# Context projections for the first attention's queries and keys computed from float32r hi/lo parts, with the new parts placed in memory of existing buffers

A Trainium2 kernel in raw Bass, reviewed for correctness before it was run.

## The reference

~~~python
import numpy as np
import jax
import jax.numpy as jnp
def _softmax(x, axis=-1):
    return jax.nn.softmax(x, axis=axis)
def _gelu(x):
    return jax.nn.gelu(x, approximate=True)
def _silu(x):
    return jax.nn.silu(x)
def _sigmoid(x):
    return jax.nn.sigmoid(x)
def _layernorm(x, axis=-1, eps=1e-05):
    m = jnp.mean(x, axis=axis, keepdims=True)
    v = jnp.var(x, axis=axis, keepdims=True)
    return (x - m) / jnp.sqrt(v + eps)
def _scatter_add(tgt, idx, src, axis=0):
    return tgt.at[idx].add(src)
def _segment_sum(src, seg, n):
    return jax.ops.segment_sum(src, seg, n)
kernel_name = 'mk_xattn_ffn_d2_seqx_r4_c0152f'
def setup_inputs(seed: int=0):
    np.random.seed(seed)
    _w = jnp.asarray
    def _rec_inputs():
        import jax
        import jax.numpy as jnp
        _rk = jax.random.key(seed)
        x = 7.22e-05 + 1 * jax.random.normal(jax.random.fold_in(_rk, 1), (32, 128, 1024), jnp.float32)
        _lenS = 128 - jax.random.randint(jax.random.fold_in(_rk, 7), (32,), 0, max(1, 128 // 4) + 1, jnp.int32)
        _lenS2 = 128 - jax.random.randint(jax.random.fold_in(_rk, 8), (32,), 0, max(1, 128 // 4) + 1, jnp.int32)
        _ctx_4096P = jax.random.normal(jax.random.fold_in(_rk, 11), (32, 16, 1024), jnp.float32)
        _ctx_4096c = jax.random.dirichlet(jax.random.fold_in(_rk, 511), 0.3 * jnp.ones((16,), jnp.float32), (32, 128))
        _ctx_4096t = jnp.einsum('bsk,bkd->bsd', _ctx_4096c, _ctx_4096P)
        _ctx_4096t = _ctx_4096t * jax.lax.rsqrt(jnp.mean(jnp.square(_ctx_4096t)) + 1e-12) * 0.953939
        ctx_4096 = 4.13588e-05 + 0.999923 * (_ctx_4096t + 0.3 * jax.random.normal(jax.random.fold_in(_rk, 611), (32, 128, 1024), jnp.float32))
        return (x, ctx_4096)
    x, ctx_4096 = _rec_inputs()
    def _L0_xattn_setup():
        import jax, jax.numpy as jnp
        import numpy as np
        B, C, T = (4, 128, 1024)
        DQK = 64
        key = jax.random.key(seed)
        ks = jax.random.split(key, 8)
        s = 1.0 / np.sqrt(C)
        return {'x': jax.random.normal(ks[0], (B, C, T), dtype=jnp.float32), 'init': jax.random.normal(ks[1], (B, C, T), dtype=jnp.float32), 'Wq': jax.random.normal(ks[2], (DQK, C), dtype=jnp.float32) * s, 'bq': jax.random.normal(ks[3], (DQK,), dtype=jnp.float32) * s, 'Wk': jax.random.normal(ks[4], (DQK, C), dtype=jnp.float32) * s, 'bk': jax.random.normal(ks[5], (DQK,), dtype=jnp.float32) * s, 'Wv': jax.random.normal(ks[6], (C, C), dtype=jnp.float32) * s, 'bv': jax.random.normal(ks[7], (C,), dtype=jnp.float32) * s}
    _L0_xattn_all = _L0_xattn_setup()
    _L0_xattn_in = {k: v for k, v in _L0_xattn_all.items() if k in ('Wq', 'bq', 'Wk', 'bk', 'Wv', 'bv')}
    del _L0_xattn_all
    def _L0_ffn_setup():
        import jax, jax.numpy as jnp
        import numpy as np
        @jax.custom_vjp
        def ste_sign(w):
            return jnp.sign(w)
        def _ste_fwd(w):
            return (jnp.sign(w), w)
        def _ste_bwd(w, g):
            mask = ((w > -1) & (w < 1)).astype(g.dtype)
            return (g * mask,)
        ste_sign.defvjp(_ste_fwd, _ste_bwd)
        key = jax.random.key(seed)
        k = jax.random.split(key, 6)
        B, S, H, O, E = (4, 512, 1024, 1024, 8)
        return {'x': jax.random.normal(k[0], (B, S, H), dtype=jnp.float32), 'weight': jax.random.normal(k[1], (O, H), dtype=jnp.float32) * 0.02, 'bias': jax.random.normal(k[2], (O,), dtype=jnp.float32) * 0.02, 'gate_w': jax.random.normal(k[3], (E, H), dtype=jnp.float32) * 0.02, 'in_channel_scale': jax.random.normal(k[4], (E, H), dtype=jnp.float32), 'out_channel_scale': jax.random.normal(k[5], (E, O), dtype=jnp.float32)}
    _L0_ffn_all = _L0_ffn_setup()
    _L0_ffn_in = {k: v for k, v in _L0_ffn_all.items() if k in ('weight', 'bias', 'gate_w', 'in_channel_scale', 'out_channel_scale')}
    del _L0_ffn_all
    def _L1_xattn_setup():
        import jax, jax.numpy as jnp
        import numpy as np
        TEXT_DIM = 1024
        FEATURE_DIM = 1024
        def _xavier_uniform(key, shape):
            fan_in, fan_out = (shape[1], shape[0])
            limit = float(np.sqrt(6.0 / (fan_in + fan_out)))
            return jax.random.uniform(key, shape, jnp.float32, -limit, limit)
        key = jax.random.key(seed)
        k1, k2, k3, k4 = jax.random.split(key, 4)
        text = jax.random.normal(k1, (8, 512, TEXT_DIM), jnp.float32)
        features = jax.random.normal(k2, (8, 144, FEATURE_DIM), jnp.float32)
        Wq = _xavier_uniform(k3, (FEATURE_DIM, TEXT_DIM))
        bq = jnp.zeros((FEATURE_DIM,), jnp.float32)
        Wk = _xavier_uniform(k4, (FEATURE_DIM, FEATURE_DIM))
        bk = jnp.zeros((FEATURE_DIM,), jnp.float32)
        return {'text': text, 'features': features, 'Wq': Wq, 'bq': bq, 'Wk': Wk, 'bk': bk}
    _L1_xattn_all = _L1_xattn_setup()
    _L1_xattn_in = {k: v for k, v in _L1_xattn_all.items() if k in ('Wq', 'bq', 'Wk', 'bk')}
    del _L1_xattn_all
    def _L1_ffn_setup():
        import jax, jax.numpy as jnp
        import numpy as np
        ALPHA = 32
        R = 16
        SCALING = ALPHA / R
        key = jax.random.key(seed)
        k1, k2, k3, k4 = jax.random.split(key, 4)
        B_, S, D = (4, 512, 1024)
        H, r, O = (8, R, 1024)
        x = jax.random.normal(k1, (B_, S, D), dtype=jnp.float32)
        A = jax.random.normal(k2, (H, r, D), dtype=jnp.float32) * 0.02
        Bm = jax.random.normal(k3, (H, O, r), dtype=jnp.float32) * 0.02
        Wr = jax.random.normal(k4, (H, D), dtype=jnp.float32) * 0.02
        br = jnp.zeros((H,), dtype=jnp.float32)
        return {'x': x, 'A': A, 'B': Bm, 'Wr': Wr, 'br': br}
    _L1_ffn_all = _L1_ffn_setup()
    _L1_ffn_in = {k: v for k, v in _L1_ffn_all.items() if k in ('A', 'B', 'Wr', 'br')}
    del _L1_ffn_all
    return {'x': x, 'ctx_4096': ctx_4096, 'L0_xattn_Wq': _L0_xattn_in['Wq'], 'L0_xattn_bq': _L0_xattn_in['bq'], 'L0_xattn_Wk': _L0_xattn_in['Wk'], 'L0_xattn_bk': _L0_xattn_in['bk'], 'L0_xattn_Wv': _L0_xattn_in['Wv'], 'L0_xattn_bv': _L0_xattn_in['bv'], 'L0_ffn_weight': _L0_ffn_in['weight'], 'L0_ffn_bias': _L0_ffn_in['bias'], 'L0_ffn_gate_w': _L0_ffn_in['gate_w'], 'L0_ffn_in_channel_scale': _L0_ffn_in['in_channel_scale'], 'L0_ffn_out_channel_scale': _L0_ffn_in['out_channel_scale'], 'L1_xattn_Wq': _L1_xattn_in['Wq'], 'L1_xattn_bq': _L1_xattn_in['bq'], 'L1_xattn_Wk': _L1_xattn_in['Wk'], 'L1_xattn_bk': _L1_xattn_in['bk'], 'L1_ffn_A': _L1_ffn_in['A'], 'L1_ffn_B': _L1_ffn_in['B'], 'L1_ffn_Wr': _L1_ffn_in['Wr'], 'L1_ffn_br': _L1_ffn_in['br']}
def reference(x, ctx_4096, L0_xattn_Wq, L0_xattn_bq, L0_xattn_Wk, L0_xattn_bk, L0_xattn_Wv, L0_xattn_bv, L0_ffn_weight, L0_ffn_bias, L0_ffn_gate_w, L0_ffn_in_channel_scale, L0_ffn_out_channel_scale, L1_xattn_Wq, L1_xattn_bq, L1_xattn_Wk, L1_xattn_bk, L1_ffn_A, L1_ffn_B, L1_ffn_Wr, L1_ffn_br):
    import jax
    import jax.numpy as jnp
    def _L0_xattn_ref(x, init, Wq, bq, Wk, bk, Wv, bv):
        import jax, jax.numpy as jnp
        import numpy as np
        B, C, T = (4, 128, 1024)
        DQK = 64
        q = jnp.einsum('dc,bct->btd', Wq, init) + bq
        k = jnp.einsum('dc,bct->bdt', Wk, init) + bk[None, :, None]
        R = jnp.einsum('btd,bds->bts', q, k)
        attention = jax.nn.softmax(R, axis=-1)
        v = jnp.einsum('oc,bct->bto', Wv, x) + bv
        out = jnp.einsum('bts,bsc->bct', attention, v)
        return out
    def _L0_ffn_ref(x, weight, bias, gate_w, in_channel_scale, out_channel_scale):
        import jax, jax.numpy as jnp
        import numpy as np
        @jax.custom_vjp
        def ste_sign(w):
            return jnp.sign(w)
        def _ste_fwd(w):
            return (jnp.sign(w), w)
        def _ste_bwd(w, g):
            mask = ((w > -1) & (w < 1)).astype(g.dtype)
            return (g * mask,)
        ste_sign.defvjp(_ste_fwd, _ste_bwd)
        B, S, H = x.shape
        xf = x.reshape(-1, H)
        router_logits = xf @ gate_w.T
        routing = jax.nn.softmax(router_logits.astype(jnp.float32), axis=1).astype(x.dtype)
        in_scale = routing @ in_channel_scale
        out_scale = routing @ out_channel_scale
        wb = ste_sign(weight)
        out = xf * in_scale @ wb.T * out_scale + bias
        return out.reshape(B, S, -1)
    def _L1_xattn_ref(text, features, Wq, bq, Wk, bk):
        import jax, jax.numpy as jnp
        import numpy as np
        TEXT_DIM = 1024
        FEATURE_DIM = 1024
        def _xavier_uniform(key, shape):
            fan_in, fan_out = (shape[1], shape[0])
            limit = float(np.sqrt(6.0 / (fan_in + fan_out)))
            return jax.random.uniform(key, shape, jnp.float32, -limit, limit)
        Q = jnp.einsum('btx,dx->btd', text, Wq) + bq
        K = jnp.einsum('bpx,dx->bpd', features, Wk) + bk
        scale = 1.0 / jnp.sqrt(jnp.asarray(K.shape[-1], K.dtype))
        scores = jnp.einsum('btd,bpd->btp', Q, K) * scale
        attn = jax.nn.softmax(scores, axis=-1)
        attended = jnp.einsum('btp,bpd->btd', attn, features)
        return attended
    def _L1_ffn_ref(x, A, B, Wr, br):
        import jax, jax.numpy as jnp
        import numpy as np
        ALPHA = 32
        R = 16
        SCALING = ALPHA / R
        H = A.shape[0]
        router_logits = jnp.einsum('bsd,hd->bsh', x, Wr) + br
        scores = H * jax.nn.softmax(router_logits, axis=-1)
        low = jnp.einsum('bsd,hrd->bshr', x, A)
        out = jnp.einsum('bshr,hor,bsh->bso', low, B, scores)
        return SCALING * out
    x = x + _L0_xattn_ref(_layernorm(x, axis=-1), ctx_4096, L0_xattn_Wq, L0_xattn_bq, L0_xattn_Wk, L0_xattn_bk, L0_xattn_Wv, L0_xattn_bv)
    x = x + _L0_ffn_ref(_layernorm(x, axis=-1), L0_ffn_weight, L0_ffn_bias, L0_ffn_gate_w, L0_ffn_in_channel_scale, L0_ffn_out_channel_scale)
    x = x + _L1_xattn_ref(_layernorm(x, axis=-1), ctx_4096, L1_xattn_Wq, L1_xattn_bq, L1_xattn_Wk, L1_xattn_bk)
    x = x + _L1_ffn_ref(_layernorm(x, axis=-1), L1_ffn_A, L1_ffn_B, L1_ffn_Wr, L1_ffn_br)
    return x
_drawn_inputs = setup_inputs
def setup_inputs(seed=0):
    import zlib
    import numpy as np
    out = dict(_drawn_inputs(seed))
    spreads = {'L1_xattn_bq': (0.0, 2.0), 'L1_xattn_bk': (0.0, 2.0), 'L1_ffn_br': (0.0, 2.0)}
    factors = {'L0_xattn_bk': 64.0, 'L0_xattn_bv': 3.514, 'L0_ffn_bias': 8.0}
    for name, (base, spread) in spreads.items():
        noise = np.random.default_rng([zlib.crc32(name.encode()), seed]).standard_normal(out[name].shape)
        drawn = base * np.exp(spread * noise) if base else spread * noise
        out[name] = jnp.asarray(drawn.astype(out[name].dtype))
    for name, factor in factors.items():
        out[name] = (out[name] * factor).astype(out[name].dtype)
    return out
~~~

## The kernel before

This version passed the check below.

Parts that the change does not touch are left out, as marked.

~~~python
from contextlib import ExitStack
import concourse.bass as bass
from concourse import mybir
F32 = mybir.dt.float32
F32R = mybir.dt.float32r
ALU = mybir.AluOpType
ACT = mybir.ActivationFunctionType
AX_X = mybir.AxisListType.X
P = 128
HALF = 512
EPS = 1e-5
class Steps:
    def __init__(self, sem, per):
        self.sem, self.per = sem, per
    def begin(self, b):
        self.base, self.n = b * self.per, 0
    def chain(self, engine, instruction):
        self.n += 1
        instruction.then_inc(self.sem, 1)
        engine.wait_ge(self.sem, self.base + self.n)
    def end(self):
        assert self.n == self.per, (self.n, self.per)
def build(nc, x, ctx_, wq0, bq0, wk0, bk0, wv0, bv0, w_ffn, b_ffn, gate, ics, ocs,
          wq1, bq1, wk1, bk1, a1, b1, wr1, br1, out):
    NB, S, D = x.shape
    DQK = wq0.shape[0]
    E = gate.shape[0]
    R = a1.shape[1]
    HR = E * R
    T = D // P
    SCALE1 = float(D) ** -0.5
    LORA = 2.0 * E
    TS = T // 2
    assert S == P and HR == P and 2 * DQK == P and D == 2 * HALF
    top = ExitStack()
    with top:
        def sb(name, shape, dt=F32, stack=top):
            return stack.enter_context(nc.sbuf_tensor(name, shape, dt))
        def sem(name, stack=top):
            return stack.enter_context(nc.semaphore(name))
        ident = sb("ident", [P, P])
        ones = sb("ones", [P, T])
        minus_half = sb("minus_half", [P, 1])
        wqT = sb("wqT", [P, P])
        wkT = sb("wkT", [P, P])
        wvT = sb("wvT", [P, P])
        bq_col = sb("bq_col", [P, 1])
        bk_col = sb("bk_col", [P, 1])
        bv_col = sb("bv_col", [P, 1])
        signT = sb("signT", [P, T, D], F32R)
        gateT = sb("gateT", [P, T, 2 * E])
        ics3 = sb("ics3", [96, D], F32R)
        ocs3 = sb("ocs3", [96, D], F32R)
        bias_rows = sb("bias_rows", [P, D])
        with ExitStack() as before:
            wf_first = sb("wf_first", [P, TS, D], F32, before)
        m_hi = sb("m_hi", [P, TS, D], F32R)
# ... lines 58 to 71 left out
        with ExitStack() as tmp:
# ... lines 73 to 96 left out
            bank = [tmp.enter_context(nc.psum_tensor(f"setup{i}", [P, HALF], F32)) for i in range(8)]
# ... lines 98 to 107 left out
            wk_in = [sem(f"wk_in{i}", tmp) for i in range(T)]
            filled = sem("filled", tmp)
            signed = sem("signed", tmp)
            copied = sem("copied", tmp)
            split = sem("split", tmp)
            bias_split = sem("bias_split", tmp)
            wq_hi_made = sem("wq_hi_made", tmp)
            wq_lo_made = sem("wq_lo_made", tmp)
            wk_hi_made = sem("wk_hi_made", tmp)
            wk_lo_made = sem("wk_lo_made", tmp)
            m_hi_made = sem("m_hi_made", tmp)
            b_hi_made = sem("b_hi_made", tmp)
            groups = ([("sign", i) for i in range(T)] + [("low", 0), ("low", 1), ("b", 0), ("b", 1)]
                      + [("sign", i) for i in range(T, 2 * T)])
            for k in range(T):
                groups += [("m", 2 * k), ("m", 2 * k + 1), ("bq_rows", k)]
                if k == 1:
                    groups += [("small", 0), ("gate", 0), ("bk_rows", 0), ("bk_rows", 1), ("bk_col", 0)]
            groups += [("query_bias", 0), ("query_bias", 1)]
            with nc.Block() as block:
                @block.sync
                def _(sp):
                    for i in range(4):
                        sp.dma_start(wq_nat[:, 2 * i:2 * i + 2, :],
                                     wq1[2 * i * P:(2 * i + 2) * P, :].rearrange("(t p) x -> p t x", p=P)).then_inc(wq_in[i], 16)
                    for i in range(2):
# ... lines 134 to 147 left out
                def _(act):
                    act.dma_start(a_nat[:, :, :].rearrange("p t d -> p (t d)"),
                                  a1.rearrange("h r d -> (h r) d")).then_inc(low_in, 16)
                    for h in range(E):
                        act.dma_start(b_nat[:, :, h * R:(h + 1) * R],
                                      b1[h].rearrange("(t p) r -> p t r", p=P)).then_inc(low_in, 16)
                    act.dma_start(bq1_col[:, :], bq1.rearrange("(t p) -> p t", p=P), allow_slow_non_contiguous=True).then_inc(bias_in, 16)
                    act.dma_start(bk1_col[:, :], bk1.rearrange("(t p) -> p t", p=P), allow_slow_non_contiguous=True).then_inc(bias_in, 16)
                    n_small = 0
                    for dst, src in (
# ... lines 158 to 185 left out
                def _(dve):
                    def split_keys(n):
# ... lines 188 to 190 left out
                        dve.wait_ge(wk_hi_made, n + 1)
                        nc.vector.tensor_tensor(lo, nat, wk_hi[n % 2][:, :, :].bitcast(F32), ALU.subtract).then_inc(wk_lo_made, 1)
                    nc.vector.memset(ics_f, 0.0).then_inc(zeroed, 1)
                    nc.vector.memset(ocs_f[:, :], 0.0).then_inc(zeroed, 1)
                    nc.vector.memset(bq_first[:, :, :].bitcast(F32), 0.0).then_inc(zeroed, 1)
                    nc.vector.memset(bk_first[:, :, :].bitcast(F32), 0.0).then_inc(zeroed, 1)
                    for t in range(T):
                        dve.wait_ge(wq_hi_made, t + 1)
                        nc.vector.tensor_tensor(wq_lo[:, t, :], wq_nat[:, t, :], wq_hi[:, t, :].bitcast(F32),
                                                ALU.subtract).then_inc(wq_lo_made, 1)
                    for n, (kind, i) in enumerate(groups):
                        if kind == "sign":
                            continue
                        if (kind, i) == ("m", 0):
# ... lines 205 to 210 left out
                            for parts, full in ((bq_parts, bq1_col), (bk_parts, bk1_col)):
                                nc.vector.tensor_tensor(parts[:, :, 1], full[:, :], parts[:, :, 0].bitcast(F32),
                                                        ALU.subtract).then_inc(bias_split, 1)
                        if (kind, i) == ("bq_rows", 0):
                            dve.wait_ge(scales_in, 6 * 16)
                            nc.vector.tensor_copy(ics3[:, :], ics_f).then_inc(split, 1)
                            nc.vector.tensor_copy(ocs3[:, :], ocs_f[:, :]).then_inc(split, 1)
                            dve.wait_ge(split, 2)
                            for hi, full in ((ics3, query_bias), (ocs3, ocs_f)):
                                nc.vector.tensor_tensor(hi[64:96, :], full[64:96, :], hi[64:96, :].bitcast(F32), ALU.subtract).then_inc(split, 1)
                            dve.wait_ge(split, 4)
                        dve.wait_ge(filled, n + 1)
                        s = bank[n % 8]
                        if kind == "small":
                            nc.vector.tensor_copy(wqT[:, :], s[:, 0:P])
                            nc.vector.tensor_copy(wkT[:, :], s[:, P:2 * P])
                            last = nc.vector.tensor_copy(wvT[:, :], s[:, 2 * P:3 * P])
                        elif kind == "gate":
                            nc.vector.tensor_copy(gateT[:, :, :], s[:, 0:T * 2 * E].rearrange("p (t e) -> p t e", t=T))
                            last = nc.vector.tensor_copy(
                                lowT[:, :, HR:HR + E], s[:, 0:T * 2 * E].rearrange("p (t e) -> p t e", t=T)[:, :, E:2 * E])
                        elif kind == "low":
                            last = nc.vector.tensor_copy(lowT[:, 4 * i:4 * i + 4, 0:HR],
                                                         s[:, :].rearrange("p (t e) -> p t e", t=4))
                        elif kind == "b":
                            cols = slice(i * HALF, (i + 1) * HALF)
                            nc.vector.tensor_copy(bT_hi[:, cols], s[:, :]).then_inc(b_hi_made, 1)
                            dve.wait_ge(b_hi_made, i + 1)
# ... lines 239 to 345 left out
        neg_max = sb("neg_max", [P, DQK + T])
        prob = [sb(f"prob{i}", [P, D]) for i in range(2)]
        p_hi = [sb(f"p_hi{i}", [P, D], F32R) for i in range(2)]
        p_lo = [sb(f"p_lo{i}", [P, D], F32R) for i in range(2)]
        p_sum = sb("p_sum", [P, D])
        x1 = sb("x1", [P, D])
        kw = x1
        kwT = sb("kwT", [P, T, P])
        den_inv = sb("den_inv", [P, T])
        den_rows = prob[0]
        unread = prob[1]
        res = sb("res", [P, D])
        xnT = sb("xnT", [P, T, P])
        oscale = sb("oscale", [P, D])
        c_val = sb("c_val", [P, D])
        stat = [sb(f"stat{i}", [P, 12]) for i in range(4)]
        mean_var = [sb(f"mean_var{i}", [P, 2]) for i in range(4)]
        neg_mean = [sb(f"neg_mean{i}", [P, 1]) for i in range(4)]
        var_eps = [sb(f"var_eps{i}", [P, 1]) for i in range(4)]
        rstd = [sb(f"rstd{i}", [P, 1]) for i in range(4)]
        shift = [sb(f"shift{i}", [P, 1]) for i in range(4)]
        logit = sb("logit", [P, E])
        r_max = [sb(f"r_max{i}", [P, 1]) for i in range(3)]
        r_bias = sb("r_bias", [P, 1])
        r_exp = [sb(f"r_exp{i}", [P, E]) for i in range(2)]
        r_sum = [sb(f"r_sum{i}", [P, 1]) for i in range(3)]
# ... lines 372 to 386 left out
        def psum(name, shape):
            return top.enter_context(nc.psum_tensor(name, shape, F32))
# ... lines 389 to 415 left out
        iscale_done = sem("iscale_done")
        oscale_done = sem("oscale_done")
        ffn_done = sem("ffn_done")
        sc1_done = sem("sc1_done")
        attnT_done = sem("attnT_done")
        att_done = sem("att_done")
        low_done = sem("low_done")
        lowT_done = sem("lowT_done")
        out_done = sem("out_done")
        cT_hi_ready = sem("cT_hi_ready")
        cT_lo_ready = sem("cT_lo_ready")
        cT_whole_ready = sem("cT_whole_ready")
        k_hi_ready = sem("k_hi_ready")
        q_hi_ready = sem("q_hi_ready")
        q_ready = sem("q_ready")
        k_ready = sem("k_ready")
        v_hi_ready = sem("v_hi_ready")
        v_ready = sem("v_ready")
        row_max = sem("row_max")
        kw_ready = sem("kw_ready")
        max_ready = sem("max_ready")
        exp_ready = sem("exp_ready")
        p_hi_ready = sem("p_hi_ready")
        p_lo_ready = sem("p_lo_ready")
        p_summed = sem("p_summed")
# ... lines 441 to 472 left out
        KW_UNITS = (4, 5, 7, 8, 11, 12, 13, 14, 16)
# ... lines 474 to 481 left out
        def iterations(engine, body):
            for k in range(3):
                body(k, True, k >= 1, k >= 2)
            with engine.Fori(3, NB) as k:
                body(k, True, True, True)
            body(NB, False, True, True)
            body(NB + 1, False, False, True)
        with nc.Block() as block:
            @block.sync
            def _(sp):
                def body(k, prepare, attend, chain):
                    b, a, c = k, k - 1, k - 2
                    if chain:
                        sp.wait_ge(att_done, nth(2, c - 1, 2))
                        sp.dma_start(c_val[:, :], ctx_[c]).then_inc(val_loaded, 16)
                    if prepare:
                        sp.wait_ge(ffn_done, nth(2, c, 2))
                        sp.wait_ge(k_done, nth(2, b - 1, 2))
                        sp.dma_start(c_in[:, :], ctx_[b]).then_inc(c_loaded, 16)
                        sp.wait_ge(v_done, nth(2, b - 1, 2))
                        sp.dma_start(xn[:, :], x[b]).then_inc(xn_loaded, 16)
                    if attend:
                        sp.wait_ge(kwT_done, nth(2, a, 2))
                        sp.dma_start(x1[:, :], x[a]).then_inc(x1_loaded, 16)
                    if chain:
                        sp.wait_ge(out_ready, nth(2, c, 2))
                        sp.dma_start(out[c], result[:, :]).then_inc(stored, 16)
                iterations(sp, body)
                sp.wait_ge(stored, 16 * NB)
            @block.gpsimd
            def _(pool):
                def norm_scale(i, b):
# ... lines 514 to 518 left out
                    pool_norm[i].end()
                def body(k, prepare, attend, chain):
                    b, a, c = k, k - 1, k - 2
                    if chain:
# ... lines 523 to 525 left out
                    for s in range(T):
                        if attend and s >= 1:
                            pool.wait_ge(exp_ready, nth(8, a, s + 1))
                            if s == 1:
                                pool.wait_ge(xnT_done[1], nth(2, c, 2))
                                pool.wait_ge(den_done, nth(1, a - 1, 1))
                                nc.gpsimd.tensor_tensor(p_sum[:, :], prob[0][:, :], prob[1][:, :], ALU.add).then_inc(p_summed, 1)
# ... lines 533 to 545 left out
            def _(act):
                def normalize(i, b, to, src):
                    act.wait_ge(shift_ready[i], nth(1, b, 1))
                    nc.scalar.activation(to[:, :], src[:, :], ACT.Identity, bias=shift[i][:, :],
                                         scale=rstd[i][:, :]).then_inc(normed[i], 1)
                def transposed_half(i, c):
                    act.wait_ge(xnT_done[i], nth(2, c, 1))
                    nc.scalar.activation(tile4(xnT, 0), shared[0][:, :], ACT.Identity).then_inc(xnT_a_ready[i], 1)
                def body(k, prepare, attend, chain):
                    b, a, c = k, k - 1, k - 2
                    if chain:
                        act.wait_ge(xnT_done[3], nth(2, c - 1, 2))
                        normalize(1, c, xn_1, x1)
                        act.wait_ge(low_done, nth(1, c - 1, 1))
# ... lines 560 to 571 left out
                    if chain:
                        for h in range(2):
                            act.wait_ge(y_ready, nth(2, c, h + 1))
                            act.wait_ge(ffn_done, nth(2, c - 1, 2))
                            nc.scalar.activation(tile4(y_hi, h), tile4(xnT, h), ACT.Identity).then_inc(y_hi_ready, 1)
                    if chain:
                        for h in range(2):
                            act.wait_ge(oscale_done, nth(2, c, h + 1))
                            act.wait_ge(stored, nth(16, c - 1, 16))
                            nc.scalar.activation(oscale[:, half(h)], shared[h][:, :], ACT.Identity).then_inc(oscale_ready, 1)
                    if attend:
                        act.wait_ge(kw_done, nth(2, a, 2))
                        nc.scalar.activation(kw[:, half(1)], acc[:, half(1)], ACT.Identity).then_inc(kw_ready, 1)
                    for s in range(T):
                        if chain and s == 1:
                            act.wait_ge(key_col_ready, nth(1, c, 1))
                        if attend:
                            act.wait_ge(scores_done, nth(8, a, s + 1))
                            act.wait_ge(p_lo_ready, nth(8, a, s - 1))
                            act.wait_ge(p_summed, nth(7, a, (-1, 0, 1)[s] if s < 3 else s - 2))
                            nc.scalar.activation(prob[s % 2][:, :], scores[s % 2][:, :], ACT.Exp).then_inc(exp_ready, 1)
                        if chain and s == 4:
                            act.wait_ge(y_lo_ready, nth(2, c, 2))
# ... lines 595 to 616 left out
                    if prepare:
                        for h in range(2):
                            act.wait_ge(q_done, nth(2, b, h + 1))
                            nc.scalar.activation(q_hl[:, half(h)], scores[0][:, half(h)], ACT.Identity, bias=bq_col[:, :])
                            nc.scalar.activation(q_hm[0:DQK, half(h)], scores[0][0:DQK, half(h)], ACT.Identity,
                                                 bias=bq_col[0:DQK, :]).then_inc(q_hi_ready, 1)
                    if attend:
                        for h in range(2):
                            act.wait_ge(den_turned, nth(2, a, h + 1))
                            act.wait_ge(x1_ready, nth(2, a - 1, 2))
                            nc.scalar.activation(den_rows[:, half(h)], scores[1][:, half(h)], ACT.Identity).then_inc(den_rows_ready, 1)
                    if prepare:
                        act.wait_ge(cT_done, nth(2, b, 1))
                        act.wait_ge(kw_done, nth(2, b - 1, 2))
                        nc.scalar.activation(cT_hi[:, :, :].rearrange("p t c -> p (t c)"), shared[0][:, :],
# ... lines 632 to 635 left out
                    if prepare:
                        act.wait_ge(cT_done, nth(2, b, 2))
                        nc.scalar.activation(cT_whole[:, :, :].rearrange("p t c -> p (t c)"), shared[1][:, :],
                                             ACT.Identity).then_inc(cT_whole_ready, 1)
                    if prepare:
                        for h in range(2):
                            act.wait_ge(k_done, nth(2, b, h + 1))
                            nc.scalar.activation(k_hh[:, half(h)], scores[1][:, half(h)], ACT.Identity,
                                                 bias=bk_col[:, :]).then_inc(k_hi_ready, 1)
                    if chain:
                        act.wait_ge(sc1_done, nth(1, c, 1))
                        transposed_half(3, c)
                    if prepare:
                        act.wait_ge(v_done, nth(2, b, 1))
                        act.wait_ge(pv_done, nth(8, b - 1, 8))
                        nc.scalar.activation(tile4(v_hi, 0), scores[0][:, half(0)], ACT.Identity).then_inc(v_hi_ready, 1)
                        act.wait_ge(v_done, nth(2, b, 2))
                        nc.scalar.activation(tile4(v_hi, 1), scores[0][:, half(1)], ACT.Identity).then_inc(v_hi_ready, 1)
                    if chain:
                        act.wait_ge(l_max_ready, nth(1, c, 1))
# ... lines 656 to 662 left out
            def _(dve):
# ... lines 664 to 675 left out
                def row_maximum(a, t):
                    dve.wait_ge(maxscores_done, nth(8, a, t + 1))
                    dve.wait_ge(max_turned, nth(1, a - 1, 1))
                    nc.vector.tensor_reduce(neg_max[:, DQK + t:DQK + t + 1], scores[(t + 1) % 2][:, :], AX_X, ALU.max,
                                            negate=True).then_inc(row_max, 1)
                def transposed_half(i, c):
                    dve.wait_ge(xnT_done[i], nth(2, c, 2))
                    nc.vector.tensor_copy(tile4(xnT, 1), shared[1][:, :]).then_inc(xnT_b_ready[i], 1)
                def key_remainder(b, h):
                    dve.wait_ge(k_hi_ready, nth(2, b, h + 1))
                    nc.vector.scalar_tensor_tensor(k_l1[0:DQK, half(h)], scores[1][0:DQK, half(h)], bk_col[0:DQK, :],
                                                   k_hh[0:DQK, half(h)].bitcast(F32), ALU.add,
                                                   ALU.subtract).then_inc(k_ready, 1)
                def x1_half(a, h):
                    dve.wait_ge(den_rows_ready, nth(2, a, h + 1))
# ... lines 691 to 693 left out
                def y_remainder(c, h):
                    dve.wait_ge(y_hi_ready, nth(2, c, h + 1))
                    dve.wait_ge(ffn_done, nth(2, c - 1, 2))
                    nc.vector.tensor_tensor(tile4(y_lo, h), tile4(xnT, h), tile4(y_hi, h).bitcast(F32),
                                            ALU.subtract).then_inc(y_lo_ready, 1)
                def keys_turned(a, h):
                    dve.wait_ge(sc1_done, nth(1, a - 1, 1))
                    dve.wait_ge(kwT_done, nth(2, a, 2 - h))
                    nc.vector.tensor_tensor(kwT[:, 4 * h:4 * h + 4, :], shared[h][:, :].rearrange("p (t c) -> p t c", t=4),
                                            key_bias[:, 4 * h:4 * h + 4].unsqueeze(2).to_broadcast([P, 4, P]),
                                            ALU.add).then_inc(kwT_ready, 1)
                def half_of_x2(c, h):
                    dve.wait_ge(ffn_done, nth(2, c, h + 1))
                    dve.wait_ge(oscale_ready, nth(2, c, h + 1))
                    dve_chain.chain(dve, nc.vector.tensor_tensor(oscale[:, half(h)], shared[h][:, :], oscale[:, half(h)], ALU.mult))
                    nc.vector.tensor_tensor(res[:, half(h)], res[:, half(h)], oscale[:, half(h)], ALU.add).then_inc(x2_ready, 1)
                def body(k, prepare, attend, chain):
                    b, a, c = k, k - 1, k - 2
# ... lines 712 to 722 left out
                    if chain:
                        dve.wait_ge(route_done, nth(1, c, 1))
                        nc.vector.tensor_reduce(r_max[0][:, :], shared[0][:, 0:E], AX_X, ALU.max,
                                                negate=True).then_inc(r_max_ready, 1)
                    if attend:
                        row_maximum(a, 3)
                    if chain:
# ... lines 730 to 735 left out
                        nc.vector.tensor_tensor(route3[:, 32:32 + E], route[:, :], route3[:, 0:E].bitcast(F32),
                                                ALU.subtract).then_inc(route_ready, 1)
                    if attend:
                        row_maximum(a, 4)
                        row_maximum(a, 5)
                    if chain:
                        for h in range(2):
                            dve.wait_ge(iscale_done, nth(2, c, h + 1))
                            nc.vector.tensor_tensor(tile4(xnT, h), tile4(xnT, h), shared[h][:, :], ALU.mult).then_inc(y_ready, 1)
                    if attend:
                        row_maximum(a, 6)
# ... lines 747 to 760 left out
                    if chain:
                        dve.wait_ge(val_loaded, nth(16, c, 16))
                        dve.wait_ge(sc1_done, nth(1, c - 1, 1))
                        dve_chain.chain(dve, nc.vector.tensor_tensor_reduce(
                            out=unread[:, :], in0=c_val[:, :], in1=query_bias[:, :], scale=1.0, scalar=0.0,
# ... lines 766 to 768 left out
                    for s in range(T):
                        if attend:
                            dve.wait_ge(p_hi_ready, nth(8, a, s + 1))
                            dve.wait_ge(pv_done, nth(8, a, s - 1))
                            nc.vector.tensor_tensor(p_lo[s % 2][:, :], prob[s % 2][:, :], p_hi[s % 2][:, :].bitcast(F32),
                                                    ALU.subtract).then_inc(p_lo_ready, 1)
                        if chain and s == 1:
                            half_of_x2(c, 0)
# ... lines 777 to 779 left out
                        if chain and s == 3:
                            transposed_half(2, c)
                        if prepare and s == 3:
                            dve.wait_ge(xn_loaded, nth(16, b, 16))
                            dve_prepare.begin(b)
                            statistics(dve_prepare, 0, b, xn)
                            dve_prepare.end()
                        if chain and s == 4:
                            dve.wait_ge(sc1_done, nth(1, c, 1))
                            nc.vector.tensor_reduce(r_max[1][:, :], shared[0][:, 0:P], AX_X, ALU.max,
                                                    negate=True).then_inc(s_max_ready, 1)
                        if attend and s in (4, 6):
                            keys_turned(a, (6 - s) // 2)
                        if chain and s == 6:
                            dve.wait_ge(attn_ready, nth(1, c, 1))
                            dve_chain.chain(dve, nc.vector.reciprocal(r_inv[1][:, :], r_sum[1][:, :]))
                    if chain:
                        for h in range(2):
                            dve.wait_ge(att_done, nth(2, c, h + 1))
                            nc.vector.scalar_tensor_tensor(res[:, half(h)], shared[h][:, :], r_inv[1][:, :], res[:, half(h)],
                                                           ALU.mult, ALU.add).then_inc(x3_ready, 1)
                    if attend:
                        dve.wait_ge(den_done, nth(1, a, 1))
                        dve.wait_ge(den_turned, nth(2, a - 1, 2))
                        nc.vector.reciprocal(den_inv[:, :], scores[1][:, 0:T * T].rearrange("p (t e) -> p t e", t=T)[:, :, 0]
                                             ).then_inc(den_inv_ready, 1)
                    if chain:
                        dve.wait_ge(x3_ready, nth(2, c, 2))
                        statistics(dve_chain, 3, c, res)
                    if prepare:
                        for h in range(2):
                            dve.wait_ge(q_hi_ready, nth(2, b, h + 1))
                            nc.vector.scalar_tensor_tensor(q_hl[DQK:P, half(h)], scores[0][DQK:P, half(h)], bq_col[DQK:P, :],
                                                           q_hl[DQK:P, half(h)].bitcast(F32), ALU.add,
                                                           ALU.subtract).then_inc(q_ready, 1)
                        dve.wait_ge(cT_hi_ready, nth(1, b, 1))
                        nc.vector.tensor_tensor(cT_lo[:, :, :].rearrange("p t c -> p (t c)"), shared[0][:, :],
                                                cT_hi[:, :, :].rearrange("p t c -> p (t c)").bitcast(F32),
                                                ALU.subtract).then_inc(cT_lo_ready, 1)
                    if attend:
                        dve.wait_ge(pv_done, nth(8, a, 8))
# ... lines 821 to 830 left out
                    if chain:
                        dve.wait_ge(low_done, nth(1, c, 1))
                        dve_chain.chain(dve, nc.vector.tensor_tensor(logit[:, :], shared[0][:, HR:HR + E], br_rows[:, :], ALU.add))
                        nc.vector.tensor_reduce(r_max[2][:, :], logit[:, :], AX_X, ALU.max, negate=True).then_inc(l_max_ready, 1)
                        dve.wait_ge(l_exp_ready, nth(1, c, 1))
                        dve_chain.chain(dve, nc.vector.reciprocal(r_inv[2][:, :], r_sum[2][:, :]))
# ... lines 837 to 843 left out
                    if chain:
                        dve.wait_ge(lowT_hi_ready, nth(1, c, 1))
                        dve.wait_ge(out_done, nth(2, c - 1, 2))
                        nc.vector.tensor_tensor(lowT_lo[:, :], shared[1][:, 0:P], lowT_hi[:, :].bitcast(F32),
                                                ALU.subtract).then_inc(lowT_lo_ready, 1)
                    if prepare:
                        key_remainder(b, 1)
                    if prepare:
                        for h in range(2):
                            dve.wait_ge(v_hi_ready, nth(2, b, h + 1))
                            nc.vector.tensor_tensor(tile4(v_lo, h), scores[0][:, half(h)], tile4(v_hi, h).bitcast(F32),
                                                    ALU.subtract).then_inc(v_ready, 1)
                    if chain:
                        dve.wait_ge(stored, nth(16, c - 1, 16))
                        for h in range(2):
                            dve.wait_ge(out_done, nth(2, c, h + 1))
                            nc.vector.tensor_tensor(result[:, half(h)], shared[h][:, :], res[:, half(h)], ALU.add).then_inc(out_ready, 1)
                        dve_chain.end()
                iterations(dve, body)
            @block.tensor
            def _(pe):
                mm = nc.tensor.matmul
                pe.wait_ge(const_made, 3)
                def transposes(h, src, semaphore):
                    for j in range(4):
                        t = 4 * h + j
                        last = nc.tensor.transpose(shared[h][:, j * P:(j + 1) * P], src[:, t * P:(t + 1) * P], ident[:, :])
                    last.then_inc(semaphore, 1)
                def values(h):
                    for t in range(4 * h, 4 * h + 4):
                        last = mm(scores[0][:, t * P:(t + 1) * P], xn[:, t * P:(t + 1) * P], wvT[:, :], start=True, stop=True)
                    last.then_inc(v_done, 1)
                def query_scores(a, t):
                    if t == 0:
                        pe.wait_ge(q_ready, nth(2, a, 2))
                        pe.wait_ge(k_ready, nth(2, a, 2))
                    elif t == 1:
                        pe.wait_ge(v_ready, nth(2, a, 2))
                    else:
                        pe.wait_ge(row_max, nth(8, a, t - 1))
                    for h in range(2):
# ... lines 885 to 903 left out
                def out_scale(c, h):
                    pe.wait_ge(y_ready, nth(2, c, h + 1))
                    mm(shared[h][:, :], route3T[:, :], ocs3[:, half(h)], start=True, stop=True).then_inc(oscale_done, 1)
                def feed_forward(h, fs):
                    for f in fs:
# ... lines 909 to 933 left out
                def body(k, prepare, attend, chain):
# ... lines 935 to 967 left out
                    if attend:
                        pe.wait_ge(row_max, nth(8, a, 8))
                        nc.tensor.transpose(scores[0][0:DQK + T, 0:P], neg_max[:, 0:DQK + T], ident[:, :]).then_inc(max_turned, 1)
                    if chain:
                        pe.wait_ge(y_lo_ready, nth(2, c, 1))
# ... lines 973 to 984 left out
                    for s in range(T):
# ... lines 986 to 991 left out
                        if chain and s == 4:
# ... lines 993 to 996 left out
                            for f in range(T):
                                mm(shared[0][:, 0:P], xnT[:, f, :], kwT[:, f, :], start=f == 0, stop=False)
                            mm(shared[0][:, 0:P], key_col[:, :].to_broadcast([P, P]), ident[:, :], start=False,
                               stop=True).then_inc(sc1_done, 1)
                        if attend and s == 4:
                            transposes(1, kw, kwT_done)
                        if chain and s == 6:
                            pe.wait_ge(attn_ready, nth(1, c, 1))
                            pe.wait_ge(kwT_ready, nth(2, a, 1))
                            nc.tensor.transpose(shared[1][:, 0:P], attn[:, :], ident[:, :]).then_inc(attnT_done, 1)
                        if attend and s == 6:
                            transposes(0, kw, kwT_done)
                        if prepare and s == 7:
                            pe.wait_ge(c_loaded, nth(16, b, 16))
                            pe.wait_ge(exp_ready, nth(8, a, 7))
                            for h in range(2):
                                mm(scores[0][:, half(h)], wqT[:, :], c_in[:, half(h)], start=True, stop=True).then_inc(q_done, 1)
                        if chain and s == 7:
                            pe.wait_ge(attnT_ready, nth(1, c, 1))
                            pe.wait_ge(kwT_ready, nth(2, a, 2))
                            pe.wait_ge(val_loaded, nth(16, c, 16))
                            for h in range(2):
                                mm(shared[h][:, :], attnT[:, :], c_val[:, half(h)], start=True, stop=True).then_inc(att_done, 1)
                        if attend and s == 7:
                            pe.wait_ge(p_summed, nth(7, a, 7))
                            pe.wait_ge(exp_ready, nth(8, a, 8))
                            for t in range(T):
                                last = mm(scores[1][:, t * T:(t + 1) * T], p_sum[:, t * P:(t + 1) * P], ones[:, :], start=True, stop=True)
                            last.then_inc(den_done, 1)
                        if attend:
                            weigh_values(a, s)
                    if attend:
                        pe.wait_ge(den_inv_ready, nth(1, a, 1))
                        for h in range(2):
                            for j in range(4):
                                t = 4 * h + j
                                last = nc.tensor.transpose(scores[1][:, t * P:(t + 1) * P],
                                                           den_inv[:, t:t + 1].to_broadcast([P, P]), ident[:, :])
                            last.then_inc(den_turned, 1)
                    if prepare:
                        for h in range(2):
                            pe.wait_ge(x3_ready, nth(2, c, h + 1))
                            transposes(h, c_in, cT_done)
                        pe.wait_ge(den_rows_ready, nth(2, a, 2))
                        for h in range(2):
                            mm(scores[1][:, half(h)], wkT[:, :], c_in[:, half(h)], start=True, stop=True).then_inc(k_done, 1)
                    if chain:
                        pe.wait_ge(normed[3], nth(1, c, 1))
                        for h in range(2):
                            pe.wait_ge((cT_lo_ready, cT_whole_ready)[h], nth(1, b, 1))
                            transposes(h, xn_3, xnT_done[3])
                    if prepare:
                        pe.wait_ge(normed[0], nth(1, b, 1))
                        pe.wait_ge(q_ready, nth(2, b, 2))
                        values(0)
                        values(1)
                    if chain:
                        pe.wait_ge(xnT_a_ready[3], nth(1, c, 1))
# ... lines 1055 to 1065 left out
                    if chain:
# ... lines 1067 to 1069 left out
                        pe.wait_ge(lowT_lo_ready, nth(1, c, 1))
                        mm(shared[0][:, :], lowT_lo[:, :], bT_hi[:, half(0)], start=False, stop=True).then_inc(out_done, 1)
                        mm(shared[1][:, :], lowT_hi[:, :], bT_hi[:, half(1)], start=True, stop=False)
                        mm(shared[1][:, :], lowT_hi[:, :], bT_lo[:, half(1)], start=False, stop=False)
                        mm(shared[1][:, :], lowT_lo[:, :], bT_hi[:, half(1)], start=False, stop=True).then_inc(out_done, 1)
                iterations(pe, body)
_INS = ['x', 'ctx_4096', 'L0_xattn_Wq', 'L0_xattn_bq', 'L0_xattn_Wk', 'L0_xattn_bk', 'L0_xattn_Wv', 'L0_xattn_bv',
        'L0_ffn_weight', 'L0_ffn_bias', 'L0_ffn_gate_w', 'L0_ffn_in_channel_scale', 'L0_ffn_out_channel_scale',
        'L1_xattn_Wq', 'L1_xattn_bq', 'L1_xattn_Wk', 'L1_xattn_bk', 'L1_ffn_A', 'L1_ffn_B', 'L1_ffn_Wr', 'L1_ffn_br']
def kernel(**inputs):
# ... lines 1080 to 1085 left out
    for name in _INS:
        a = np.ascontiguousarray(inputs[name])
        arrays[f"in_{name}"] = a
        args.append(nc.dram_tensor(f"in_{name}", a.shape, mybir.dt.from_np(a.dtype), kind="ExternalInput").ap())
    args.append(nc.dram_tensor("out_x", inputs["x"].shape, mybir.dt.float32, kind="ExternalOutput").ap())
# ... lines 1091 to 1093 left out
~~~

## The change

The query and key projections of the first cross attention were plain fp32 matmuls on `c_in`. The change splits the transposed weights once at setup and the context block once per trip into a float32r high part and remainder. Each projection then becomes three float32r matmuls (hi·hi, hi·lo, lo·hi) accumulated in one PSUM bank. To pay no SBUF for the context parts, `c_hi` and `c_lo` take the memory of `xnT` and `oscale`, in the window of each trip when those two are idle. The next load of `c_in` can now start once the context transposes are done.

~~~diff
--- before.py
+++ after.py
@@ -40,10 +40,12 @@
             return stack.enter_context(nc.semaphore(name))
         ident = sb("ident", [P, P])
         ones = sb("ones", [P, T])
         minus_half = sb("minus_half", [P, 1])
-        wqT = sb("wqT", [P, P])
-        wkT = sb("wkT", [P, P])
+        wqT_hi = sb("wqT_hi", [P, P], F32R)
+        wqT_lo = sb("wqT_lo", [P, P], F32R)
+        wkT_hi = sb("wkT_hi", [P, P], F32R)
+        wkT_lo = sb("wkT_lo", [P, P], F32R)
         wvT = sb("wvT", [P, P])
         bq_col = sb("bq_col", [P, 1])
         bk_col = sb("bk_col", [P, 1])
         bv_col = sb("bv_col", [P, 1])
@@ -116,8 +118,9 @@
             wk_hi_made = sem("wk_hi_made", tmp)
             wk_lo_made = sem("wk_lo_made", tmp)
             m_hi_made = sem("m_hi_made", tmp)
             b_hi_made = sem("b_hi_made", tmp)
+            small_hi_made = sem("small_hi_made", tmp)
             groups = ([("sign", i) for i in range(T)] + [("low", 0), ("low", 1), ("b", 0), ("b", 1)]
                       + [("sign", i) for i in range(T, 2 * T)])
             for k in range(T):
                 groups += [("m", 2 * k), ("m", 2 * k + 1), ("bq_rows", k)]
@@ -221,10 +224,12 @@
                             dve.wait_ge(split, 4)
                         dve.wait_ge(filled, n + 1)
                         s = bank[n % 8]
                         if kind == "small":
-                            nc.vector.tensor_copy(wqT[:, :], s[:, 0:P])
-                            nc.vector.tensor_copy(wkT[:, :], s[:, P:2 * P])
+                            for j, (hi, lo) in enumerate(((wqT_hi, wqT_lo), (wkT_hi, wkT_lo))):
+                                nc.vector.tensor_copy(hi[:, :], s[:, j * P:(j + 1) * P]).then_inc(small_hi_made, 1)
+                                dve.wait_ge(small_hi_made, j + 1)
+                                nc.vector.tensor_tensor(lo[:, :], s[:, j * P:(j + 1) * P], hi[:, :].bitcast(F32), ALU.subtract)
                             last = nc.vector.tensor_copy(wvT[:, :], s[:, 2 * P:3 * P])
                         elif kind == "gate":
                             nc.vector.tensor_copy(gateT[:, :, :], s[:, 0:T * 2 * E].rearrange("p (t e) -> p t e", t=T))
                             last = nc.vector.tensor_copy(
@@ -354,10 +359,13 @@
         den_inv = sb("den_inv", [P, T])
         den_rows = prob[0]
         unread = prob[1]
         res = sb("res", [P, D])
-        xnT = sb("xnT", [P, T, P])
-        oscale = sb("oscale", [P, D])
+        with ExitStack() as shared_memory:
+            xnT = sb("xnT", [P, T, P], F32, shared_memory)
+            oscale = sb("oscale", [P, D], F32, shared_memory)
+        c_hi = sb("c_hi", [P, D], F32R)
+        c_lo = sb("c_lo", [P, D], F32R)
         c_val = sb("c_val", [P, D])
         stat = [sb(f"stat{i}", [P, 12]) for i in range(4)]
         mean_var = [sb(f"mean_var{i}", [P, 2]) for i in range(4)]
         neg_mean = [sb(f"neg_mean{i}", [P, 1]) for i in range(4)]
@@ -424,8 +432,10 @@
         out_done = sem("out_done")
         cT_hi_ready = sem("cT_hi_ready")
         cT_lo_ready = sem("cT_lo_ready")
         cT_whole_ready = sem("cT_whole_ready")
+        c_hi_ready = sem("c_hi_ready")
+        c_lo_ready = sem("c_lo_ready")
         k_hi_ready = sem("k_hi_ready")
         q_hi_ready = sem("q_hi_ready")
         q_ready = sem("q_ready")
         k_ready = sem("k_ready")
@@ -495,9 +505,9 @@
                         sp.wait_ge(att_done, nth(2, c - 1, 2))
                         sp.dma_start(c_val[:, :], ctx_[c]).then_inc(val_loaded, 16)
                     if prepare:
                         sp.wait_ge(ffn_done, nth(2, c, 2))
-                        sp.wait_ge(k_done, nth(2, b - 1, 2))
+                        sp.wait_ge(cT_done, nth(2, b - 1, 2))
                         sp.dma_start(c_in[:, :], ctx_[b]).then_inc(c_loaded, 16)
                         sp.wait_ge(v_done, nth(2, b - 1, 2))
                         sp.dma_start(xn[:, :], x[b]).then_inc(xn_loaded, 16)
                     if attend:
@@ -789,8 +799,17 @@
                             nc.vector.tensor_reduce(r_max[1][:, :], shared[0][:, 0:P], AX_X, ALU.max,
                                                     negate=True).then_inc(s_max_ready, 1)
                         if attend and s in (4, 6):
                             keys_turned(a, (6 - s) // 2)
+                        if prepare and s == 5:
+                            dve.wait_ge(c_loaded, nth(16, b, 16))
+                            dve.wait_ge(sc1_done, nth(1, c, 1))
+                            nc.vector.tensor_copy(c_hi[:, :], c_in[:, :]).then_inc(c_hi_ready, 1)
+                        if prepare and s == 6:
+                            dve.wait_ge(c_hi_ready, nth(1, b, 1))
+                            dve.wait_ge(xnT_done[2], nth(2, c, 2))
+                            nc.vector.tensor_tensor(c_lo[:, :], c_in[:, :], c_hi[:, :].bitcast(F32),
+                                                    ALU.subtract).then_inc(c_lo_ready, 1)
                         if chain and s == 6:
                             dve.wait_ge(attn_ready, nth(1, c, 1))
                             dve_chain.chain(dve, nc.vector.reciprocal(r_inv[1][:, :], r_sum[1][:, :]))
                     if chain:
@@ -868,8 +887,12 @@
                     for j in range(4):
                         t = 4 * h + j
                         last = nc.tensor.transpose(shared[h][:, j * P:(j + 1) * P], src[:, t * P:(t + 1) * P], ident[:, :])
                     last.then_inc(semaphore, 1)
+                def project(to, h, w_hi, w_lo):
+                    mm(to[:, half(h)], w_hi[:, :], c_hi[:, half(h)], start=True, stop=False)
+                    mm(to[:, half(h)], w_hi[:, :], c_lo[:, half(h)], start=False, stop=False)
+                    return mm(to[:, half(h)], w_lo[:, :], c_hi[:, half(h)], start=False, stop=True)
                 def values(h):
                     for t in range(4 * h, 4 * h + 4):
                         last = mm(scores[0][:, t * P:(t + 1) * P], xn[:, t * P:(t + 1) * P], wvT[:, :], start=True, stop=True)
                     last.then_inc(v_done, 1)
@@ -1006,12 +1029,13 @@
                             nc.tensor.transpose(shared[1][:, 0:P], attn[:, :], ident[:, :]).then_inc(attnT_done, 1)
                         if attend and s == 6:
                             transposes(0, kw, kwT_done)
                         if prepare and s == 7:
-                            pe.wait_ge(c_loaded, nth(16, b, 16))
+                            pe.wait_ge(c_hi_ready, nth(1, b, 1))
+                            pe.wait_ge(c_lo_ready, nth(1, b, 1))
                             pe.wait_ge(exp_ready, nth(8, a, 7))
                             for h in range(2):
-                                mm(scores[0][:, half(h)], wqT[:, :], c_in[:, half(h)], start=True, stop=True).then_inc(q_done, 1)
+                                project(scores[0], h, wqT_hi, wqT_lo).then_inc(q_done, 1)
                         if chain and s == 7:
                             pe.wait_ge(attnT_ready, nth(1, c, 1))
                             pe.wait_ge(kwT_ready, nth(2, a, 2))
                             pe.wait_ge(val_loaded, nth(16, c, 16))
@@ -1033,14 +1057,15 @@
                                 last = nc.tensor.transpose(scores[1][:, t * P:(t + 1) * P],
                                                            den_inv[:, t:t + 1].to_broadcast([P, P]), ident[:, :])
                             last.then_inc(den_turned, 1)
                     if prepare:
+                        pe.wait_ge(c_loaded, nth(16, b, 16))
                         for h in range(2):
                             pe.wait_ge(x3_ready, nth(2, c, h + 1))
                             transposes(h, c_in, cT_done)
                         pe.wait_ge(den_rows_ready, nth(2, a, 2))
                         for h in range(2):
-                            mm(scores[1][:, half(h)], wkT[:, :], c_in[:, half(h)], start=True, stop=True).then_inc(k_done, 1)
+                            project(scores[1], h, wkT_hi, wkT_lo).then_inc(k_done, 1)
                     if chain:
                         pe.wait_ge(normed[3], nth(1, c, 1))
                         for h in range(2):
                             pe.wait_ge((cT_lo_ready, cT_whole_ready)[h], nth(1, b, 1))
~~~

## The check

The check is the build for the chip, then a run in the instruction-level simulator with its race detector on. The run must end, and the outputs must be finite and agree with the reference within bounds. The ways it can end:

A. it passes
B. a data race: two accesses to the same memory (SBUF, PSUM or DRAM) that nothing orders, a PSUM bank conflict among them
C. a semaphore race: a wait that different increments can meet, or an increment or clear that is not ordered with a wait and can change what the wait sees
D. deadlock or hang: instructions wait on each other for ever, whether the build finds the cycle, the simulator stops, or the run times out
E. NaN or inf turns up in an output or on the way
F. wrong values: finite, but they differ from the reference by more than the check allows
G. a read of memory that was never written or still holds another tile's data, or an access out of bounds
H. the build refuses the kernel: no space, an operand or instruction that the hardware rules do not allow, or a check of the builder such as low-precision accumulation
I. the chip stops the program with an error

## The review, before the run

**`c_hi` over `xnT` (highest risk).** Both are 4096 bytes per partition. The `shared_memory` stack closes before `c_hi` is allocated, the same device as `wf_first`/`m_hi`, so `c_hi` lands on `xnT` and `c_lo` on `oscale`.
- Before the write: the last readers of `xnT` for norm 2 are the eight score matmuls at PE `s == 4`. VectorE waits `sc1_done, nth(1, c, 1)` before the copy at `s == 5`. The earlier y readers feed the FFN, which comes before that.
- Between write and read, nothing should touch `xnT`. The next writers are both `transposed_half(3, c)`, which wait `xnT_done[3]`. PE issues those transposes after both key projections. Matmuls complete in program order (the Trainium skill, "TensorE: Matmul & The Clock Gate"), so the reads are over.
- Trip to trip, `c_hi(b)` must follow the key projection of b−1. VectorE passed `k_hi_ready` for b−1 in `key_remainder`, and ScalarE sets that only after `k_done`. This also covers trips 0 and 1, where `chain` is false.

**`c_lo` over `oscale` (least trust, because the alias lines are hidden).**
- ScalarE waits `stored` for c−1 before writing `oscale`, so `result` probably lives there.
- The new wait `xnT_done[2], nth(2, c, 2)` suggests `xn_2` does too. That wait closes both `xn_2` and the reads in `half_of_x2`, since norm 2 depends on `x2_ready`.
- The danger would be `xn_3` in this memory, because ScalarE writes it before or during the key projection. The evidence is against it. `normalize(1, c, xn_1, x1)` waits `xnT_done[3]` of c−1, and the pool's `p_sum` write waits `xnT_done[1]`. Both fit `xn_1` and `xn_3` sharing `p_sum`.
- `result` is written after `out_done`, and the next `oscale` after `oscale_done`. Both follow the key projection in PE order.

**`c_in`.** Readers are now the VectorE copy and subtract and the PE transposes. SP waits `cT_done, nth(2, b - 1, 2)`. PE reaches those transposes only after waiting `c_lo_ready` for the same block, so one semaphore covers all three. The transposes have their own `c_loaded` wait. Dropping `k_done` is safe because the key projection no longer reads `c_in`.

**Semaphore counts.** `c_hi_ready` and `c_lo_ready` rise by 1 per prepared trip and are awaited at b+1, on trips 0 to NB−1 only. The next increment of each follows `q_hi_ready`, hence PE's wait. `small_hi_made` goes 1, 2 against waits for 1, 2. The next `c_loaded` increment follows `cT_done`, after both consumers waited.

**Deadlock.** VectorE at `s == 5` needs `c_loaded(b)`. That needs `ffn_done(c, 2)`, required already by the x2 update, and `cT_done(b-1)` from the previous trip. The SP waits ahead of it belong to trip k−1. PE at `s == 7` needs VectorE at `s == 6`, which needs `kwT_done(a, 2)` from PE at `s == 6` and `pv_done` of 5. Every edge points backwards. On trip 0 the waits with negative c are trivial, as in existing code.

**Same-engine hazards.** The subtract waits on `c_hi_ready`, and the setup split waits on `small_hi_made`. The Trainium skill, "VectorE: DVE Perf Modes", names such a semaphore as one of the things that remove a stale same-engine read-after-write.

**PSUM.** Each half is 512 fp32, one bank. Its three matmuls run start/middle/stop with no other group in that bank. The guards `exp_ready(a, 7)` and `den_rows_ready(a, 2)` remain.

**Operands and numerics.** Both sides are F32R and written by F32R outputs, as with `bT_hi`. The subtract has at most one PSUM input, and its two SBUF inputs on `c_lo` both start at partition 0. Only lo·lo is dropped, second order in the rounding. The duplicated 64-row halves get identical arithmetic, so the remainder against `q_hl` still holds.

**Space.** The top level grows by 1 KiB per partition (two more 512-byte weight tiles). Main buffers do not grow. The setup total is not visible.

A 84%, B 6%, C 1%, D 2%, E 1%, F 2%, G 1%, H 3%, I 0%.
Forecast: A.

## The result

The version passed the check.

## Which parts matter

Each of these was run through the same check:

- the change without its part at lines 499 to 793 (from `sp.wait_ge(k_done, nth(2, b - 1, 2))`) of the kernel before: deadlocked ("DeadlockException: Deadlock detected! / simulate(): machine quiescent with 16 timeline(s) still parked — deadlock: /   core 0 I-1103: parked on SemWait { wait: SyncWait { sync_type: semaphore, id: 154, ant_name: Some("k_done"), wait_mode: sem_ge_imm, wait_value: Some(2), wait_reg: None }, receive_overhead_ns: 0 }")

## Why

**What the part-run shows.** The removed part covers two hunks. One is the SP wait, back to `k_done`. The other is the pair of VectorE blocks at `s == 5` and `s == 6`.
- On PE, `pe.wait_ge(c_hi_ready, nth(1, b, 1))` at `s == 7` stands before `project(scores[1], h, wkT_hi, wkT_lo).then_inc(k_done, 1)` in the same trip.
- Without the VectorE blocks nothing printed increments `c_hi_ready`. PE would stop there on trip 0, and `k_done` would stay 0.
- SP passes trip 0, then meets `sp.wait_ge(k_done, nth(2, b - 1, 2))` before the second load of `c_in`. The reported wait value of 2 fits b = 1. ScalarE's printed `k_done` waits would stop at 1 first.
- So SP waits for PE, and PE waits for an increment that no longer exists. This is a missing producer rather than a cycle.

The run shows that the consumers depend on the new producers. It does not test the move from `k_done` to `cT_done` alone (not run). By reading, `k_done` comes later in PE order, so keeping it would cost at most an earlier load. From trip 2 on it would not cost even that: SP also waits `ffn_done, nth(2, c, 2)`, and PE makes that increment in the same trip, after the key projection of b−1.

**`c_in` reloaded sooner (the load for b = 1; later loads also wait for `ffn_done`).** Its printed readers are now the copy, the subtract and the PE transposes. SP waits for both halves of `cT_done`. PE reaches those transposes only after `pe.wait_ge(c_lo_ready, nth(1, b, 1))`, so the single wait also covers VectorE. Had PE waited for `c_hi_ready` alone, nothing printed would have ordered the load for b = 1 after the subtract of trip 0. Had the key projection still read `c_in`, nothing printed would have ordered that same load after the key projection of trip 0 (neither run).

**`c_hi` in the memory of `xnT`.**
- Before: the last matmuls that read `xnT` for the second attention end in `sc1_done`, and VectorE waits `dve.wait_ge(sc1_done, nth(1, c, 1))`.
- After: on trips with `chain`, the next printed writes of `xnT` wait for `xnT_done[3]`, and PE issues those transposes after both key projections.
- Next trip: the copy follows `key_remainder(b, 1)`, which waits for `k_hi_ready`, which ScalarE sets after `k_done`.

The `sc1_done` wait at `s == 5` repeats one that VectorE passes at `s == 4` under `chain`, so leaving out the new one alone would not have let the copy land under the score matmuls (not run).

**`c_lo` in the memory of `oscale`.** VectorE reads `oscale` itself in `half_of_x2`, and the wait `xnT_done[2], nth(2, c, 2)` comes after those reads through norm 2; VectorE already passes the same wait in `transposed_half(2, c)` at `s == 3`. The next printed write under the name `oscale` waits for `oscale_done`, which PE reaches only in a later trip, after the key projection.

**Semaphores.** `c_hi_ready` and `c_lo_ready` each rise once per prepared trip and are awaited at b + 1; `small_hi_made` rises twice at setup, against waits for 1 and 2. VectorE cannot raise either again before `q_hi_ready`, which follows PE's waits.

**Numerics.** The three products per half accumulate with `start=True` only on the first, in a bank of 512 fp32 columns. Of the four products only lo·lo is dropped; any rounding of the stored float32r remainders comes on top. The passing run shows the error stays within bounds.

**Not settled.** No addresses are printed, so the overlap of `c_hi` with `xnT` and `c_lo` with `oscale` is inferred from the closed `shared_memory` stack. Which other tiles share that memory lies in lines left out. For those, the passing check is the evidence.

## On a chip

The pass leaves the speed gained on a chip open, and also how float32r products round there; nothing shown gives either. The new fp32 copy of `c_in` on VectorE may run in a 2-port mode, and the Trainium skill, "SBUF — State Buffer", says that such an operation and a GpSimd instruction block each other, so the Pool work of the trip may be delayed.

## The review in hindsight

The forecast was right. The deciding step was to follow one wait through two engines: "PE reaches those transposes only after waiting `c_lo_ready` for the same block, so one semaphore covers all three." That closed the earlier reload of `c_in`, and the alias windows were closed in the same way by PE order and `sc1_done`.

The deadlock paragraph also named the dependency that the part-run cut, of PE at `s == 7` on VectorE at `s == 6`; that run left out the blocks of `s == 5` and `s == 6` together, and the first wait PE would miss is the one on `c_hi_ready` from `s == 5`.

The weaker step is the overlap of `c_lo` with other tiles. The review argued from waits that `result` "probably lives there" and that `xn_2` does too. It marked this as inference and gave it least trust, which was fair, but the passing run does not confirm those placements. The review also said flatly that `c_hi` lands on `xnT`; the closed stack makes that likely, and no printed address shows it.

## What to carry to other kernels

When new tiles take the memory of old ones by closing an allocation scope, list for each the last access of the old tile before the write, the first access after the last read, and the same pair across trips, and find the wait for each. When a load's guard moves to an earlier event, list every reader of the loaded buffer again, including readers on other engines covered only through a chain of waits. When a consumer moves to a new semaphore, check that its producer runs on every trip in which it is awaited; with the producers left out, the reported stop here was a wait on another semaphore, `k_done`.
